# A change to a kernel

A Trainium2 kernel in raw Bass. Each change is traced through the code before it is run; then its result is given, and at the end why.

## The inputs

The reference program's inputs, by name, type and shape:

~~~text
dense_ctx: float32 [2048, 16]
ids: int32 [2048, 39]
tbl_0: float32 [1250, 16]
tbl_1: float32 [1250, 16]
tbl_2: float32 [125000, 16]
tbl_3: float32 [1250, 16]
tbl_4: float32 [1000, 16]
tbl_5: float32 [1250, 16]
tbl_6: float32 [125000, 16]
tbl_7: float32 [12500, 16]
tbl_8: float32 [125000, 16]
tbl_9: float32 [1000, 16]
tbl_10: float32 [1250, 16]
tbl_11: float32 [125000, 16]
tbl_12: float32 [125000, 16]
tbl_13: float32 [1000, 16]
tbl_14: float32 [1000, 16]
tbl_15: float32 [1000, 16]
tbl_16: float32 [1000, 16]
tbl_17: float32 [125000, 16]
tbl_18: float32 [1000, 16]
tbl_19: float32 [1250, 16]
tbl_20: float32 [1000, 16]
tbl_21: float32 [1250, 16]
tbl_22: float32 [12500, 16]
tbl_23: float32 [1000, 16]
tbl_24: float32 [1000, 16]
tbl_25: float32 [125000, 16]
tbl_26: float32 [12500, 16]
tbl_27: float32 [12500, 16]
tbl_28: float32 [1250, 16]
tbl_29: float32 [125000, 16]
tbl_30: float32 [1000, 16]
tbl_31: float32 [1250, 16]
tbl_32: float32 [1250, 16]
tbl_33: float32 [12500, 16]
tbl_34: float32 [1000, 16]
tbl_35: float32 [1000, 16]
tbl_36: float32 [12500, 16]
tbl_37: float32 [12500, 16]
tbl_38: float32 [12500, 16]
W_top1: float32 [272, 512]
b_top1: float32 [512]
W_top2: float32 [512, 256]
b_top2: float32 [256]
W_top3: float32 [256, 1]
L0_rec_W0: float32 [128, 1521, 1]
L0_rec_W1: float32 [128, 4992, 1]
~~~

## The kernel

This version passes the check below. Lines that stand in the diff are not repeated here, as marked.

~~~python
import numpy as np
import concourse.bass as bass
from concourse import mybir
from contextlib import ExitStack
F32 = mybir.dt.float32
F32R = mybir.dt.float32r
BF16 = mybir.dt.bfloat16
I32 = mybir.dt.int32
ALU = mybir.AluOpType
ACT = mybir.ActivationFunctionType
P = 128
F = 39
D = 16
B = 2048
NT = B // P
HID = 128
DG = 4
CH = D // DG
NCOL = DG * P
NB = 8
NG = P // NB
FX = F + 1
FULL = 6
PT = FULL + 1
REST = 12
HH, LH, HL = 0, 32, 64
RROWS = HL + REST
SLOTS = CH * PT
# ... lines 29 to 40 stand in the diff
    left = [-1] * P
    for start in (HH, LH, HL):
        left[start:start + REST] = base
    others = [f for f in range(REST, F) for _ in range(3)] + list(range(REST, REST + P - 3 * F))
    for r in range(P):
        if left[r] < 0:
            left[r] = others.pop(0)
    room = [FULL * left.count(f) + (1 if f < REST else 0) for f in range(F)]
    held = [[] for _ in range(F)]
    def move(pair, f, seen):
        seen.add(f)
        if len(held[f]) < room[f]:
            held[f].append(pair)
            return True
        for n, other in enumerate(held[f]):
            if other[0] == other[1]:
                continue
            to = other[0] if other[1] == f else other[1]
            if to in seen:
                continue
            held[f][n] = pair
            if move(other, to, seen):
                return True
            held[f][n] = other
        return False
    for i in range(F):
        for j in range(i, F):
            assert move((i, j), i, set()) or move((i, j), j, set())
    right = [[-1] * P for _ in range(PT)]
    def second(f):
        i, j = held[f].pop(0)
        return j if i == f else i
    for n, f in enumerate(base):
        for start in (HH, LH, HL):
            right[FULL][start + n] = held[f][0][0] if held[f][0][1] == f else held[f][0][1]
        held[f].pop(0)
    for t in range(FULL):
        for r in range(P):
            right[t][r] = second(left[r])
    return left, right
# ... lines 81 to 87 stand in the diff
            return ctx.enter_context(nc.sbuf_tensor(name, shape, dt))
        def sem(name):
            return ctx.enter_context(nc.semaphore(name))
# ... lines 91 to 129 stand in the diff
        turn = bank[6]
        turnb = turn[:, :].bitcast(BF16)
        gl = bank[7]
# ... lines 133 to 138 stand in the diff
        idx_ready = [sem(f"idx_ready{s}") for s in range(2)]
        gathered = [sem(f"gathered{s}") for s in range(2)]
        gathers_begun = sem("gathers_begun")
        part_h, part_r, part_m, part_l = sem("part_h"), sem("part_r"), sem("part_m"), sem("part_l")
        xt_filled, xt_drained = sem("xt_filled"), sem("xt_drained")
        x1_filled, x1_drained = sem("x1_filled"), sem("x1_drained")
        ht_filled, ht_drained = sem("ht_filled"), sem("ht_drained")
        left_filled, left_drained = sem("left_filled"), sem("left_drained")
        right_filled = sem("right_filled")
        z_done, zh_done, zl_done, z_used = sem("z_done"), sem("zh_done"), sem("zl_done"), sem("z_used")
        h_filled, h_drained = sem("h_filled"), sem("h_drained")
        xb_done = sem("xb_done")
        g_filled, g_drained = sem("g_filled"), sem("g_drained")
        l2_filled, l2_drained = sem("l2_filled"), sem("l2_drained")
# ... lines 153 to 159 stand in the diff
            with engine.Fori(1, NT // 2 - 1) as i:
                for n in (2, 3):
                    tile(2 * i + n % 2, i, n)
            for n in (NT - 2, NT - 1, NT, NT + 1):
                tile(n, n // 2, n)
        def rows(j):
            return RROWS if j == FULL else P
        def buffer_free(engine, chunk, j):
            if j == FULL:
# ... lines 169 to 174 stand in the diff
            ids_v = ids.rearrange("(t p) f -> t p f", p=P)
            for s in range(2):
# ... lines 177 to 201 stand in the diff
            def gather(s):
                for f in range(F):
                    nc.gpsimd.indirect_dma_start(
                        out=X[:, s, f * D:(f + 1) * D], out_offset=None, in_=tables[f],
                        in_offset=bass.IndirectOffsetOnAxis(ap=idx[:, s, f:f + 1], axis=0),
                    ).then_inc(gathered[s], 16)
            for s in range(2):
                pool.wait_ge(idx_ready[s], 16)
                gather(s)
# ... lines 211 to 356 stand in the diff
                        low(t, k - ZL_LAG)
# ... lines 358 to 368 stand in the diff
            def turn_x(t, n, part):
                for d in range(8 * part, 8 * part + 8):
                    last = nc.tensor.transpose(turnb[0:NSPLIT, (d % 8) * P:(d % 8 + 1) * P],
                                               X3[:, d, :, :].rearrange("p s f -> p (s f)"), IDB[:, :])
                last.then_inc(xt_filled, 1)
            def select_left(c, cc, n):
                MM(ring[1][:, :], SEL[:, PT, :], XT[:, n % 2, :, DG * cc:DG * cc + DG],
                   start=True, stop=True).then_inc(left_filled, 1)
            def select_right(t, n, k):
                c, j = k // PT, k % PT
                MM(ring[BANK[j]][0:rows(j), :], SEL[:, j, 0:rows(j)],
                   XT[:, n % 2, :, DG * c:DG * c + DG],
                   start=True, stop=True).then_inc(right_filled, 1)
            def layer1(t, k):
                c, j = k // PT, k % PT
                s = k % PT
                pe.wait_ge(zl_done, SLOTS * t + k + 1)
                if j == 0:
                    at_least(pe, h_drained, CH * t + c - 1)
                out = acc[c % 2][:, :]
                if j == FULL:
                    MM(out, W0H[0:RROWS, j, :], ZH[0:RROWS, s, :], start=False, stop=True).then_inc(h_filled, 1)
                else:
                    MM(out, W0H[:, j, :], ZH[:, s, :], start=(j == 0), stop=False)
                    MM(out, W0H[:, j, :], ZL[:, s, :], start=False, stop=False)
                    MM(out, W0L[:, j, :], ZH[:, s, :], start=False, stop=False).then_inc(z_used, 1)
            pe.wait_ge(part_l, 1)
            pe.wait_ge(s_cst, 3)
            turn_x(0, 0, 0)
            pe.wait_ge(xt_drained, 1)
            turn_x(0, 0, 1)
# ... lines 400 to 405 stand in the diff
                    item = SLOTS * t + k
                    C = CH * t + c
                    if n < NT:
                        if j == 5 and (c < CH - 1 or n < NT - 1):
                            at_least(pe, z_done, PT * C + 2)
                            if c == 1:
                                pe.wait_ge(xt_drained, 2 * t + 2)
                            if c == CH - 1:
                                pe.wait_ge(xt_drained, 2 * t + 3)
                                select_left(C + 1, 0, n + 1)
                            else:
                                select_left(C + 1, c + 1, n)
                        if j == 1:
                            pe.wait_ge(left_drained, C + 1)
                        else:
                            at_least(pe, z_done, PT * C + FREE[j])
                        select_right(t, n, k)
                    if n < NT and k >= L1_LAG:
                        layer1(t, k - L1_LAG)
                    if 1 <= n <= NT and k < L1_LAG:
                        layer1(t - 1, k - L1_LAG + SLOTS)
                    if 2 <= n and k < L2_SLOTS:
                        if k == 0:
                            pe.wait_ge(g_drained, NG * (t - 1))
                        for f in range(L2_PER * k, min(L2_PER * k + L2_PER, F)):
# ... lines 431 to 507 stand in the diff
    import concourse.bacc as bacc
    from concourse.bass_utils import run_bass_kernel_spmd
    left, right = pair_tables()
    arrays = {}
    def lay(name, a):
        arrays[name] = np.ascontiguousarray(a)
    lay("ids", inputs["ids"])
    for f in range(F):
        lay(f"tbl_{f}", inputs[f"tbl_{f}"])
    wanted = np.full((PT + 2, P), -1)
    wanted[:PT] = right
    wanted[PT] = left
    wanted[PT + 1, :F] = np.arange(F)
# ... lines 521 to 527 stand in the diff
    ll = np.broadcast_to(np.array(left), (PT, P))
    rr = np.array(right)
    li = np.where(rr < 0, F, ll)
    ri = np.where(rr < 0, F, rr)
    lay("w0a", pad[:, li, ri].transpose(2, 1, 0).reshape(P, -1))
    same = li == ri
    lay("w0b", pad[:, np.where(same, F, ri), np.where(same, F, li)].transpose(2, 1, 0).reshape(P, -1))
    lay("w1t", np.asarray(inputs["L0_rec_W1"]).reshape(HID, F, HID).transpose(2, 1, 0).reshape(HID, F * HID))
    lay("wt1", inputs["W_top1"])
    lay("wt2", inputs["W_top2"])
    lay("wt3", np.asarray(inputs["W_top3"]).reshape(TOP2 // P, P).T)
    lay("b1", np.asarray(inputs["b_top1"]).reshape(TOP1 // P, P).T)
    lay("b2", np.asarray(inputs["b_top2"]).reshape(TOP2 // P, P).T)
    lay("denset", np.asarray(inputs["dense_ctx"]).T)
    nc = bacc.Bacc("TRN2", target_bir_lowering=False, num_devices=1)
# ... lines 543 to 549 stand in the diff
~~~

## The check

Each version is built for the chip and then run in the instruction-level simulator with its race detector on. The run must end, and the outputs must be finite and agree with the reference within bounds. A version can fail by a data race, a semaphore race, a deadlock, NaN or inf, wrong values, a read of memory that it has not written, or a refusal by the build. The simulator fills memory that was never written with NaN and refuses most reads of bytes that still belong to an earlier tile.

## Change 1, to the kernel above

~~~diff
--- before.py
+++ after.py
@@ -29,12 +29,15 @@
 L1_LAG = 4
 ZL_LAG = 2
 NZ = 4
+UNITS = 7
 NSPLIT = 3 * F
 TOP1, TOP2 = 512, 256
 DENSE = 16
 BC = 512
 XT_A, X1_A, XT_B, X1_B = 24, 25, 26, 27
-HT0, G0 = 5, 9
+HT_AT, G0 = (7, 11, 15, 19), 9
+SPLIT, MLP0 = 21, 6
+DROWS = HL + DENSE
 L2_SLOTS, L2_PER = 8, 5
 def pair_tables():
     base = list(range(REST))
@@ -81,7 +84,7 @@
 def at_least(engine, semaphore, value):
     if not isinstance(value, int) or value > 0:
         engine.wait_ge(semaphore, value)
-def dlrm(nc, ids, tables, sel, ident, mask, w0a, w0b, w1t, wt1, b1, wt2, b2, wt3, denset, y):
+def dlrm(nc, ids, tables, sel, ident, w0a, w0b, w1t, wt1, b1, wt2, b2, wt3, denset, y):
     ctx = ExitStack()
     with ctx:
         def sb(name, shape, dt=F32):
@@ -91,39 +94,46 @@
         idx = sb("idx", [P, 2, F], I32)
         X = sb("X", [P, 2, F * D])
         X3 = sb("X3", [P, D, 3, F], BF16)
-        R1 = sb("R1", [P, D, F])
         XT = sb("XT", [NSPLIT, 2, P, D], BF16)
         LEFT = sb("LEFT", [P, 2, NCOL])
         Z = sb("Z", [P, NZ, NCOL])
         ZH = sb("ZH", [P, PT, NCOL], F32R)
         ZL = sb("ZL", [P, PT, NCOL], F32R)
-        H = sb("H", [P, P, D])
-        HT = sb("HT", [P, NG, HID])
-        X1 = sb("X1", [P, NG, FX])
-        XB = sb("XB", [P, NG, FX, NB])
+        H = sb("H", [P, 2, P, D])
+        HTH = sb("HTH", [P, 2, 4, HID], F32R)
+        HTL = sb("HTL", [P, 2, 4, HID], F32R)
+        X1H = sb("X1H", [P, NG, FX], F32R)
+        X1L = sb("X1L", [P, NG, FX], F32R)
+        XBH = sb("XBH", [P, NB, NG, FX], F32R)
+        XBL = sb("XBL", [P, NB, NG, FX], F32R)
         G = sb("G", [P, FX, P])
-        W0H = sb("W0H", [P, PT, HID], F32R)
-        W0L = sb("W0L", [P, PT, HID], F32R)
+        W0H = sb("W0H", [P, PT + 1, HID], F32R)
+        W0L = sb("W0L", [P, PT + 1, HID], F32R)
         W1 = sb("W1", [P, F, HID])
         WT1 = sb("WT1", [P, 2, TOP1])
-        WT1D = sb("WT1D", [DENSE, TOP1])
-        WT2 = sb("WT2", [P, TOP1 // P, TOP2])
+        WTD = sb("WTD", [DROWS, TOP1], F32R)
+        WT2H = sb("WT2H", [P, TOP1 // P, TOP2], F32R)
+        WT2L = sb("WT2L", [P, TOP1 // P, TOP2], F32R)
         WT3 = sb("WT3", [P, TOP2 // P])
         B1 = sb("B1", [P, TOP1 // P])
         B2 = sb("B2", [P, TOP2 // P])
         ZT = sb("ZT", [P, 2, B])
-        DT = sb("DT", [DENSE, B])
         SEL = sb("SEL", [NSPLIT, PT + 1, P], BF16)
         SELX = sb("SELX", [NSPLIT, FX], BF16)
         IDF = sb("IDF", [P, P])
         IDB = sb("IDB", [P, P], BF16)
-        MASK = sb("MASK", [P, NB])
-        YS = sb("YS", [1, B])
         SELF = G[0:NSPLIT, 0:PT + 2, :]
-        W0A = XB[:, 0:3, :, :].rearrange("p g f b -> p (g f b)")[:, 0:PT * HID]
-        W0B = XB[:, 3:6, :, :].rearrange("p g f b -> p (g f b)")[:, 0:PT * HID]
-        M1 = ctx.enter_context(nc.sbuf_tensor("M1", [P, TOP1 // P, BC], F32))
-        M2 = ctx.enter_context(nc.sbuf_tensor("M2", [P, TOP2 // P, BC], F32))
+        W0S = G[:, 10:10 + 2 * PT, :].rearrange("p (o t) h -> p o t h", o=2)
+        WT2S = Z[:, 2:4, :].rearrange("p a (b m) -> p (a b) m", m=TOP2)
+        WTDS = LEFT[0:DROWS, 0, :]
+        ZTH, ZTL = ZH[:, 4:6, :], ZL[:, 4:6, :]
+        M1H, M1L = ZH[:, 0:4, :], ZL[:, 0:4, :]
+        M1 = Z[:, 2:4, :]
+        M2 = Z[:, 0:2, :]
+        DT = X1H[0:DROWS, :, :].rearrange("p g f -> p (g f)")[:, 0:BC]
+        WT1H = W0H[:, :, :].rearrange("p (q a) h -> p q (a h)", q=2)
+        WT1L = W0L[:, :, :].rearrange("p (q a) h -> p q (a h)", q=2)
+        YS = X[0:1, 0, 0:BC]
         bank = [ctx.enter_context(nc.psum_tensor(f"bank{n}", [P, NCOL], F32)) for n in range(8)]
         ring = bank[0:4]
         acc = bank[4:6]
@@ -133,6 +143,13 @@
         s_in = sem("constants_loaded")
         s_w = sem("weights_loaded")
         s_cst = sem("constants_ready")
+        s_zero = sem("buffers_zeroed")
+        s_top = sem("mlp_high_ready")
+        s_topl = sem("mlp_weights_ready")
+        s_dense = sem("dense_loaded")
+        zt_high, zt_low = sem("mlp_input_high"), sem("mlp_input_low")
+        m_high, m_low = sem("mlp_hidden_high"), sem("mlp_hidden_low")
+        x1_low, ht_low = sem("x1_low_done"), sem("ht_low_done")
         s_w0s = sem("w0_summed")
         s_w0h = sem("w0_high_ready")
         s_w0l = sem("w0_ready")
@@ -153,7 +170,7 @@
         out1_done = sem("out1_done")
         m_filled, m_drained = sem("mlp_filled"), sem("mlp_drained")
         s_y = sem("y_stored")
-        NCONST = 3
+        NCONST, NWEIGHT = 2, 11
         def walk(engine, tile):
             for n in (0, 1):
                 tile(n, n // 2, n)
@@ -169,6 +186,7 @@
                 at_least(engine, h_filled, chunk)
             else:
                 at_least(engine, z_used, FULL * chunk - FULL + j + 1)
+        print('left', nc.sbuf_bytes_remaining() if callable(nc.sbuf_bytes_remaining) else nc.sbuf_bytes_remaining)
         block = ctx.enter_context(nc.Block())
         @block.sync
         def _(sp):
@@ -177,25 +195,45 @@
                 sp.dma_start(idx[:, s, :], ids_v[s, :, :]).then_inc(idx_ready[s], 16)
             sp.dma_start(SELF, sel.rearrange("p (t m) -> p t m", m=P)).then_inc(s_in, 16)
             sp.dma_start(IDF[:, :], ident).then_inc(s_in, 16)
-            sp.dma_start(MASK[:, :], mask).then_inc(s_in, 16)
-            sp.dma_start(W0A, w0a).then_inc(s_w, 16)
-            sp.dma_start(W0B, w0b).then_inc(s_w, 16)
+            for o, w in enumerate((w0a, w0b)):
+                sp.dma_start(W0S[:, o, :, :], w.rearrange("p (t h) -> p t h", h=HID)).then_inc(s_w, 16)
             sp.dma_start(W1[:, :, :], w1t.rearrange("q (f h) -> q f h", h=HID)).then_inc(s_w, 16)
             sp.dma_start(WT1[:, :, :], wt1[0:2 * P, :].rearrange("(t p) m -> p t m", p=P)).then_inc(s_w, 16)
-            sp.dma_start(WT1D[:, :], wt1[2 * P:2 * P + DENSE, :]).then_inc(s_w, 16)
-            sp.dma_start(WT2[:, :, :], wt2.rearrange("(t p) m -> p t m", p=P)).then_inc(s_w, 16)
+            sp.dma_start(WT2S, wt2.rearrange("(t p) m -> p t m", p=P)).then_inc(s_w, 16)
+            sp.wait_ge(s_zero, 1)
+            for r in (HH, LH, HL):
+                sp.dma_start(WTDS[r:r + DENSE, :], wt1[2 * P:2 * P + DENSE, :]).then_inc(s_w, 16)
             sp.dma_start(WT3[:, :], wt3).then_inc(s_w, 16)
             sp.dma_start(B1[:, :], b1).then_inc(s_w, 16)
             sp.dma_start(B2[:, :], b2).then_inc(s_w, 16)
-            sp.dma_start(DT[:, :], denset).then_inc(s_w, 16)
-            with sp.Fori(1, NT // 2) as i:
+            def spread(t):
+                sp.wait_ge(x1_low, 2 * t + 2)
+                for XB, X1 in ((XBH, X1H), (XBL, X1L)):
+                    for b in range(NB):
+                        sp.dma_start(XB[D * b:D * b + D, b, :, :].bitcast(F32),
+                                     X1[D * b:D * b + D, :, :].bitcast(F32)).then_inc(xb_done, 16)
+            sp.wait_ge(s_zero, 5)
+            def store(c):
+                sp.wait_ge(m_drained, UNITS * (c + 1))
+                sp.dma_start(y[:, c * BC:(c + 1) * BC], YS).then_inc(s_y, 16)
+            with sp.Fori(0, NT // 2 - 1) as i:
                 for s in range(2):
-                    sp.wait_ge(gathered[s], i * (16 * F))
-                    sp.dma_start(idx[:, s, :], ids_v[bass.ds(2 * i + s, 1), :, :]
+                    sp.wait_ge(gathered[s], i * (16 * F) + 16 * F)
+                    sp.dma_start(idx[:, s, :], ids_v[bass.ds(2 * i + s + 2, 1), :, :]
                                  .rearrange("o p f -> (o p) f")).then_inc(idx_ready[s], 16)
+                    spread(2 * i + s)
+            for t in (NT - 2, NT - 1):
+                spread(t)
             for c in range(B // BC):
-                sp.wait_ge(m_drained, 7 * (c + 1))
-                sp.dma_start(y[:, c * BC:(c + 1) * BC], YS[0:1, c * BC:(c + 1) * BC]).then_inc(s_y, 16)
+                if c < 2:
+                    sp.wait_ge(z_done, SLOTS * NT)
+                else:
+                    sp.wait_ge(zt_low, 2 * c - 2)
+                for r in (HH, LH, HL):
+                    sp.dma_start(LEFT[r:r + DENSE, c % 2, :], denset[:, c * BC:(c + 1) * BC]).then_inc(s_dense, 16)
+                if c >= 1:
+                    store(c - 1)
+            store(B // BC - 1)
             sp.wait_ge(s_y, 16 * (B // BC))
         @block.gpsimd
         def _(pool):
@@ -211,146 +249,193 @@
             with pool.Fori(1, NT // 2) as i:
                 for s in range(2):
                     pool.wait_ge(idx_ready[s], 16 * i + 16)
-                    pool.wait_ge(part_r, 2 * i + s - 1)
+                    pool.wait_ge(part_l, 2 * i + s - 1)
                     pool.sem_inc(gathers_begun, 1)
                     gather(s)
         @block.scalar
         def _(act):
             A = nc.scalar.activation
-            act.wait_ge(s_in, 16 * NCONST)
-            A(SEL[:, :, :], SELF[:, 0:PT + 1, :], ACT.Copy).then_inc(s_cst, 1)
-            A(SELX[:, :], SELF[:, PT + 1, 0:FX], ACT.Copy).then_inc(s_cst, 1)
-            A(IDB[:, :], IDF[:, :], ACT.Copy).then_inc(s_cst, 1)
             def first_part(t, half, n):
                 act.wait_ge(gathered[n % 2], half * (16 * F) + 16 * F)
                 at_least(act, xt_filled, 2 * t)
                 A(X3[:, :, 0, :], X[:, n % 2, :].rearrange("p (f d) -> p d f", d=D), ACT.Copy).then_inc(part_h, 1)
             def second_part(t, n):
                 act.wait_ge(part_r, t + 1)
-                A(X3[:, :, 1, :], R1[:, :, :], ACT.Copy).then_inc(part_m, 1)
+                A(X3[:, :, 1, :], X[:, n % 2, :].rearrange("p (f d) -> p d f", d=D), ACT.Copy).then_inc(part_m, 1)
             def drain_xt(t, n, part):
                 act.wait_ge(xt_filled, 2 * t + part + 1)
                 A(XT[:, n % 2, :, 8 * part:8 * part + 8],
                   turnb[0:NSPLIT, :].rearrange("p (d b) -> p b d", b=P), ACT.Copy).then_inc(xt_drained, 1)
-            def drain_left(c, m):
-                act.wait_ge(left_filled, c + 1)
-                A(LEFT[:, m % 2, :], ring[1][:, :], ACT.Copy).then_inc(left_drained, 1)
+            def drain_left(chunk, cc):
+                act.wait_ge(left_filled, chunk + 1)
+                A(LEFT[:, cc % 2, :], ring[1][:, :], ACT.Copy).then_inc(left_drained, 1)
+            def drain_h(t, n, cc):
+                act.wait_ge(h_filled, CH * t + cc + 1)
+                A(H[:, n % 2, :, DG * cc:DG * cc + DG], acc[cc % 2][:, :].rearrange("p (b d) -> p b d", d=DG),
+                  ACT.Copy).then_inc(h_drained, 1)
+            def high_ht(t, q):
+                act.wait_ge(ht_filled, 4 * t + q + 1)
+                A(HTH[:, q % 2, :, :], turn[:, :].rearrange("p (g h) -> p g h", h=HID), ACT.Copy).then_inc(ht_drained, 1)
+            def drain_g(t, g):
+                act.wait_ge(g_filled, NG * t + g + 1)
+                A(G[:, :, NB * g:NB * g + NB], gl[:, 0:FX * NB].rearrange("p (b f) -> p f b", b=NB),
+                  ACT.Copy).then_inc(g_drained, 1)
+            def high_x1(t, part):
+                act.wait_ge(x1_filled, 2 * t + part + 1)
+                at_least(act, xb_done, 16 * 2 * NB * t)
+                A(X1H[:, 8 * part:8 * part + 8, 0:F],
+                  turn[:, 0:8 * FX].rearrange("p (g f) -> p g f", f=FX)[:, :, 0:F], ACT.Copy).then_inc(x1_drained, 1)
+            def mlp_input(c):
+                if c >= 1:
+                    act.wait_ge(m_filled, UNITS * (c - 1) + 4)
+                act.wait_ge(out1_done, 4 * c + 4)
+                act.wait_ge(l2_drained, 4 * c + 4)
+                if c == 0:
+                    A(WT1H, WT1[:, :, :], ACT.Copy).then_inc(s_top, 1)
+                A(ZTH, ZT[:, :, c * BC:(c + 1) * BC], ACT.Copy).then_inc(zt_high, 1)
+                act.wait_ge(s_dense, 48 * (c + 1))
+                if c == 0:
+                    act.wait_ge(xb_done, 16 * 2 * NB * NT)
+                A(DT, LEFT[0:DROWS, c % 2, :], ACT.Copy).then_inc(zt_high, 1)
+            def mlp(u):
+                c, m = u // UNITS, u % UNITS
+                act.wait_ge(m_filled, u + 1)
+                out = bank[u % 4][:, :]
+                if m < 4:
+                    at_least(act, m_low, 4 * c + m - 1)
+                    A(M1[:, m % 2, :], out, ACT.Relu, bias=B1[:, m:m + 1]).then_inc(m_drained, 1)
+                    act.wait_ge(m_drained, u + 1)
+                    A(M1H[:, m, :], M1[:, m % 2, :], ACT.Copy).then_inc(m_high, 1)
+                elif m < 6:
+                    A(M2[:, m - 4, :], out, ACT.Relu, bias=B2[:, m - 4:m - 3]).then_inc(m_drained, 1)
+                else:
+                    at_least(act, s_y, 16 * c)
+                    A(YS, out[0:1, :], ACT.Copy).then_inc(m_drained, 1)
+                if m == 4 and c < B // BC - 2:
+                    mlp_input(c + 1)
             def tile(t, half, n):
                 for k in range(SLOTS):
                     c, j = k // PT, k % PT
-                    item = SLOTS * t + k
+                    was = k - 1
+                    if n < NT and j == 5 and (c < CH - 1 or n < NT - 1):
+                        drain_left(CH * t + c + 1, c + 1)
+                    if 1 <= n <= NT:
+                        if k == 0:
+                            high_x1(t - 1, 1)
+                        if k == L1_LAG:
+                            drain_h(t - 1, n - 1, CH - 1)
+                        if was in HT_AT:
+                            high_ht(t - 1, HT_AT.index(was))
+                        if G0 <= was < G0 + NG:
+                            drain_g(t - 1, was - G0)
                     if n < NT:
-                        if j == 5 and (c < CH - 1 or n < NT - 1):
-                            drain_left(CH * t + c + 1, c + 1)
-                        act.wait_ge(z_done, item + 1)
-                        buffer_free(act, CH * t + c, j)
-                        A(ZH[0:rows(j), k % PT, :], Z[0:rows(j), k % NZ, :], ACT.Copy).then_inc(zh_done, 1)
-                    for cc in range(CH):
-                        if (PT * cc + PT - 1 + L1_LAG + 1) % SLOTS == k:
-                            own = PT * cc + PT - 1 + L1_LAG + 1 < SLOTS
-                            if (n < NT) if own else (1 <= n <= NT):
-                                chunk = CH * (t if own else t - 1) + cc
-                                act.wait_ge(h_filled, chunk + 1)
-                                A(H[:, :, DG * cc:DG * cc + DG], acc[cc % 2][:, :].rearrange("p (b d) -> p b d", d=DG),
-                                  ACT.Copy).then_inc(h_drained, 1)
-                    if 1 <= n <= NT:
-                        if k < NB:
-                            if k == 0:
-                                act.wait_ge(x1_drained, 2 * t)
-                            A(XB[:, :, 0:F, k], X1[:, :, 0:F], ACT.Copy, scale=MASK[:, k:k + 1]).then_inc(xb_done, 1)
-                        if HT0 <= k < HT0 + 4:
-                            q = k - HT0
-                            act.wait_ge(ht_filled, 4 * (t - 1) + q + 1)
-                            A(HT[:, 4 * q:4 * q + 4, :], turn[:, :].rearrange("p (g h) -> p g h", h=HID),
-                              ACT.Copy).then_inc(ht_drained, 1)
+                        for cc in range(CH - 1):
+                            if k == PT * (cc + 1) + L1_LAG:
+                                drain_h(t, n, cc)
+                        if was == X1_A:
+                            high_x1(t, 0)
+                    if n < NT - 1:
+                        if k == SPLIT:
+                            first_part(t + 1, half + n % 2, n + 1)
+                        if k == SPLIT + 1:
+                            second_part(t + 1, n + 1)
+                        if was in (XT_A, XT_B):
+                            drain_xt(t + 1, n + 1, int(was == XT_B))
                     if 2 <= n and k == 0:
                         act.wait_ge(g_drained, NG * (t - 1))
                         A(ZT[:, 0, bass.ds((t - 2) * P, P)], G[:, F, :], ACT.Copy).then_inc(out1_done, 1)
                     if 2 <= n and k == L2_SLOTS:
                         act.wait_ge(l2_filled, t - 1)
-                        act.wait_ge(out1_done, t - 1)
                         A(ZT[:, 1, bass.ds((t - 2) * P, P)], gl[:, 0:P], ACT.Copy).then_inc(l2_drained, 1)
-                    if 1 <= n <= NT and G0 <= k < G0 + NG:
-                        g = k - G0
-                        act.wait_ge(g_filled, NG * (t - 1) + g + 1)
-                        A(G[:, :, NB * g:NB * g + NB], gl[:, 0:FX * NB].rearrange("p (f b) -> p f b", b=NB),
-                          ACT.Copy).then_inc(g_drained, 1)
-                    if n < NT - 1:
-                        if k == 21:
-                            first_part(t + 1, half + n % 2, n + 1)
-                        if k == 22:
-                            second_part(t + 1, n + 1)
-                        if k in (XT_A, XT_B):
-                            drain_xt(t + 1, n + 1, int(k == XT_B))
-                    if n < NT and k in (X1_A, X1_B):
-                        part = int(k == X1_B)
-                        act.wait_ge(x1_filled, 2 * t + part + 1)
-                        if part == 0:
-                            at_least(act, xb_done, NB * t)
-                        A(X1[:, 8 * part:8 * part + 8, :], turn[:, 0:8 * FX].rearrange("p (g f) -> p g f", f=FX),
-                          ACT.Copy).then_inc(x1_drained, 1)
+                    if n < NT:
+                        act.wait_ge(z_done, SLOTS * t + k + 1)
+                        buffer_free(act, CH * t + c, j)
+                        A(ZH[0:rows(j), j, :], Z[0:rows(j), k % NZ, :], ACT.Copy).then_inc(zh_done, 1)
+                    if n == NT and k == MLP0 - 1:
+                        mlp_input(0)
+                    if n == NT and MLP0 <= was < MLP0 + 3 * UNITS:
+                        mlp(was - MLP0)
+            act.wait_ge(s_in, 16 * NCONST)
+            A(SEL[:, :, :], SELF[:, 0:PT + 1, :], ACT.Copy).then_inc(s_cst, 1)
+            A(SELX[:, :], SELF[:, PT + 1, 0:FX], ACT.Copy).then_inc(s_cst, 1)
+            A(IDB[:, :], IDF[:, :], ACT.Copy).then_inc(s_cst, 1)
+            act.wait_ge(s_w, 16 * NWEIGHT)
+            A(WT2H[:, :, :], WT2S, ACT.Copy).then_inc(s_top, 1)
+            A(WTD[:, :], WTDS, ACT.Copy).then_inc(s_top, 1)
+            act.wait_ge(s_w0s, 1)
+            A(W0H[:, 0:PT, :], W0S[:, 0, :, :], ACT.Copy).then_inc(s_w0h, 1)
             first_part(0, 0, 0)
             second_part(0, 0)
-            act.wait_ge(s_w0s, 1)
-            A(W0H[:, :, :], W0A.rearrange("p (t h) -> p t h", h=HID), ACT.Copy).then_inc(s_w0h, 1)
             drain_xt(0, 0, 0)
             drain_xt(0, 0, 1)
+            act.wait_ge(s_topl, 2)
             drain_left(0, 0)
-            act.wait_ge(s_w0l, 2)
-            for g in range(NG):
-                A(XB[:, g, F, :], MASK[:, :], ACT.Copy).then_inc(s_w0h, 1)
             walk(act, tile)
-            u = 0
-            for c in range(B // BC):
-                for m in range(TOP1 // P):
-                    u += 1
-                    act.wait_ge(m_filled, u)
-                    A(M1[:, m, :], bank[(u - 1) % 4][:, :], ACT.Relu, bias=B1[:, m:m + 1]).then_inc(m_drained, 1)
-                for m in range(TOP2 // P):
-                    u += 1
-                    act.wait_ge(m_filled, u)
-                    A(M2[:, m, :], bank[(u - 1) % 4][:, :], ACT.Relu, bias=B2[:, m:m + 1]).then_inc(m_drained, 1)
-                u += 1
-                act.wait_ge(m_filled, u)
-                A(YS[0:1, c * BC:(c + 1) * BC], bank[(u - 1) % 4][0:1, :], ACT.Copy).then_inc(m_drained, 1)
+            mlp_input(B // BC - 1)
+            for u in range(3 * UNITS, 4 * UNITS):
+                mlp(u)
         @block.vector
         def _(dve):
             TT = nc.vector.tensor_tensor
-            def remainders(t, n):
+            def first_rest(t, n):
                 dve.wait_ge(part_h, t + 1)
-                TT(R1[:, :, :], X[:, n % 2, :].rearrange("p (f d) -> p d f", d=D), X3[:, :, 0, :],
-                   ALU.subtract).then_inc(part_r, 1)
+                x = X[:, n % 2, :].rearrange("p (f d) -> p d f", d=D)
+                TT(x, x, X3[:, :, 0, :], ALU.subtract).then_inc(part_r, 1)
             def last_part(t, n):
                 dve.wait_ge(part_m, t + 1)
-                TT(X3[:, :, 2, :], R1[:, :, :], X3[:, :, 1, :], ALU.subtract).then_inc(part_l, 1)
+                TT(X3[:, :, 2, :], X[:, n % 2, :].rearrange("p (f d) -> p d f", d=D), X3[:, :, 1, :],
+                   ALU.subtract).then_inc(part_l, 1)
             def low(t, k):
-                item = SLOTS * t + k
-                dve.wait_ge(zh_done, item + 1)
-                s = k % PT
-                buffer_free(dve, CH * t + k // PT, s)
-                if k % PT == FULL:
+                j = k % PT
+                dve.wait_ge(zh_done, SLOTS * t + k + 1)
+                buffer_free(dve, CH * t + k // PT, j)
+                if j == FULL:
                     r = slice(LH, LH + REST)
-                    TT(ZH[r, s, :], Z[r, k % NZ, :], ZH[r, s, :].bitcast(F32), ALU.subtract).then_inc(zl_done, 1)
+                    TT(ZH[r, j, :], Z[r, k % NZ, :], ZH[r, j, :].bitcast(F32), ALU.subtract).then_inc(zl_done, 1)
                 else:
-                    TT(ZL[:, s, :], Z[:, k % NZ, :], ZH[:, s, :].bitcast(F32), ALU.subtract).then_inc(zl_done, 1)
-            remainders(0, 0)
-            last_part(0, 0)
-            dve.wait_ge(s_w, 160)
-            TT(W0A, W0A, W0B, ALU.add).then_inc(s_w0s, 1)
-            dve.wait_ge(s_w0h, 1)
-            TT(W0L[:, :, :], W0A.rearrange("p (t h) -> p t h", h=HID), W0H[:, :, :].bitcast(F32),
-               ALU.subtract).then_inc(s_w0l, 1)
-            dve.wait_ge(s_w0l, 1)
-            nc.vector.tensor_copy(W0H[HL:HL + REST, FULL, :], W0L[HL:HL + REST, FULL, :].bitcast(F32)).then_inc(s_w0l, 1)
+                    TT(ZL[:, j, :], Z[:, k % NZ, :], ZH[:, j, :].bitcast(F32), ALU.subtract).then_inc(zl_done, 1)
+            def low_ht(t, q):
+                dve.wait_ge(ht_drained, 4 * t + q + 1)
+                TT(HTL[:, q % 2, :, :], turn[:, :].rearrange("p (g h) -> p g h", h=HID),
+                   HTH[:, q % 2, :, :].bitcast(F32), ALU.subtract).then_inc(ht_low, 1)
+            def low_x1(t, part):
+                dve.wait_ge(x1_drained, 2 * t + part + 1)
+                gs = slice(8 * part, 8 * part + 8)
+                TT(X1L[:, gs, 0:F], turn[:, 0:8 * FX].rearrange("p (g f) -> p g f", f=FX)[:, :, 0:F],
+                   X1H[:, gs, 0:F].bitcast(F32), ALU.subtract).then_inc(x1_low, 1)
+            def mlp_input(c):
+                if c == 0:
+                    dve.wait_ge(h_filled, CH * NT)
+                    dve.wait_ge(s_top, 3)
+                    TT(WT1L, WT1[:, :, :], WT1H.bitcast(F32), ALU.subtract).then_inc(s_topl, 1)
+                dve.wait_ge(zt_high, 2 * c + 1)
+                TT(ZTL, ZT[:, :, c * BC:(c + 1) * BC], ZTH.bitcast(F32), ALU.subtract).then_inc(zt_low, 1)
+                dve.wait_ge(zt_high, 2 * c + 2)
+                r = slice(LH, LH + DENSE)
+                TT(DT[r, :], LEFT[r, c % 2, :], DT[r, :].bitcast(F32), ALU.subtract).then_inc(zt_low, 1)
+            def mlp(u):
+                c, m = u // UNITS, u % UNITS
+                if m < 4:
+                    dve.wait_ge(m_high, 4 * c + m + 1)
+                    TT(M1L[:, m, :], M1[:, m % 2, :], M1H[:, m, :].bitcast(F32), ALU.subtract).then_inc(m_low, 1)
+                if m == 4 and c < B // BC - 2:
+                    mlp_input(c + 1)
             def tile(t, half, n):
                 for k in range(SLOTS):
                     c, j = k // PT, k % PT
-                    item = SLOTS * t + k
+                    was = k - 1
+                    if 1 <= n <= NT:
+                        if k == 0:
+                            low_x1(t - 1, 1)
+                        if was in HT_AT:
+                            low_ht(t - 1, HT_AT.index(was))
+                    if n < NT and was == X1_A:
+                        low_x1(t, 0)
                     if n < NT:
                         if j == 0:
                             dve.wait_ge(left_drained, CH * t + c + 1)
-                        dve.wait_ge(right_filled, item + 1)
-                        at_least(dve, zl_done, item + 1 - NZ)
+                        dve.wait_ge(right_filled, SLOTS * t + k + 1)
+                        at_least(dve, zl_done, SLOTS * t + k + 1 - NZ)
                         TT(Z[0:rows(j), k % NZ, :], LEFT[0:rows(j), c % 2, :], ring[BANK[j]][0:rows(j), :],
                            ALU.mult).then_inc(z_done, 1)
                     if n < NT and k >= ZL_LAG:
@@ -358,11 +443,36 @@
                     if 1 <= n <= NT and k < ZL_LAG:
                         low(t - 1, k - ZL_LAG + SLOTS)
                     if n < NT - 1:
-                        if k == 21:
-                            remainders(t + 1, n + 1)
-                        if k == 22:
+                        if k == SPLIT:
+                            first_rest(t + 1, n + 1)
+                        if k == SPLIT + 1:
                             last_part(t + 1, n + 1)
+                    if n == NT and k == MLP0 - 1:
+                        mlp_input(0)
+                    if n == NT and MLP0 <= was < MLP0 + 3 * UNITS:
+                        mlp(was - MLP0)
+            nc.vector.memset(WTDS, 0.0).then_inc(s_zero, 1)
+            nc.vector.memset(XBH[:, :, :, :].bitcast(F32), 0.0).then_inc(s_zero, 1)
+            nc.vector.memset(XBL[:, :, :, :].bitcast(F32), 0.0).then_inc(s_zero, 1)
+            nc.vector.memset(X1H[:, :, F:FX].bitcast(F32), 1.0).then_inc(s_zero, 1)
+            nc.vector.memset(X1L[:, :, F:FX].bitcast(F32), 0.0).then_inc(s_zero, 1)
+            dve.wait_ge(s_w, 16 * NWEIGHT)
+            TT(W0S[:, 0, :, :], W0S[:, 0, :, :], W0S[:, 1, :, :], ALU.add).then_inc(s_w0s, 1)
+            dve.wait_ge(s_top, 2)
+            TT(WT2L[:, :, :], WT2S, WT2H[:, :, :].bitcast(F32), ALU.subtract).then_inc(s_topl, 1)
+            r = slice(HL, HL + DENSE)
+            TT(WTD[r, :], WTDS[r, :], WTD[r, :].bitcast(F32), ALU.subtract).then_inc(s_topl, 1)
+            dve.wait_ge(s_w0h, 1)
+            TT(W0L[:, 0:PT, :], W0S[:, 0, :, :], W0H[:, 0:PT, :].bitcast(F32), ALU.subtract).then_inc(s_w0l, 1)
+            dve.wait_ge(s_w0l, 1)
+            r = slice(HL, HL + REST)
+            nc.vector.tensor_copy(W0H[r, FULL, :], W0L[r, FULL, :].bitcast(F32)).then_inc(s_w0l, 1)
+            first_rest(0, 0)
+            last_part(0, 0)
             walk(dve, tile)
+            mlp_input(B // BC - 1)
+            for u in range(3 * UNITS, 4 * UNITS):
+                mlp(u)
         @block.tensor
         def _(pe):
             MM = nc.tensor.matmul
@@ -400,6 +510,36 @@
             pe.wait_ge(xt_drained, 1)
             select_left(0, 0, 0)
             pe.wait_ge(s_w0l, 2)
+            pe.wait_ge(s_w, 16 * NWEIGHT)
+            def mlp(u):
+                c, m = u // UNITS, u % UNITS
+                cols = slice(c * BC, (c + 1) * BC)
+                at_least(pe, m_drained, u - 3)
+                out = bank[u % 4][:, :]
+                if m < 4:
+                    ms = slice(m * P, (m + 1) * P)
+                    if m == 0:
+                        pe.wait_ge(s_topl, 3)
+                        pe.wait_ge(zt_low, 2 * c + 2)
+                    for q in range(2):
+                        MM(out, WT1H[:, q, ms], ZTH[:, q, :], start=(q == 0), stop=False)
+                        MM(out, WT1H[:, q, ms], ZTL[:, q, :], start=False, stop=False)
+                        MM(out, WT1L[:, q, ms], ZTH[:, q, :], start=False, stop=False)
+                    MM(out, WTD[:, ms], DT, start=False, stop=True).then_inc(m_filled, 1)
+                elif m < 6:
+                    ms = slice((m - 4) * P, (m - 3) * P)
+                    for q in range(TOP1 // P):
+                        if m == 4:
+                            pe.wait_ge(m_low, 4 * c + q + 1)
+                        MM(out, WT2H[:, q, ms], M1H[:, q, :], start=(q == 0), stop=False)
+                        MM(out, WT2H[:, q, ms], M1L[:, q, :], start=False, stop=False)
+                        last = MM(out, WT2L[:, q, ms], M1H[:, q, :], start=False, stop=(q == TOP1 // P - 1))
+                    last.then_inc(m_filled, 1)
+                else:
+                    pe.wait_ge(m_drained, UNITS * c + 6)
+                    for q in range(TOP2 // P):
+                        last = MM(out[0:1, :], WT3[:, q:q + 1], M2[:, q, :], start=(q == 0), stop=(q == 1))
+                    last.then_inc(m_filled, 1)
             def tile(t, half, n):
                 for k in range(SLOTS):
                     c, j = k // PT, k % PT
@@ -431,77 +571,59 @@
                             last = MM(gl[:, 0:P], W1[:, f, :], G[:, f, :], start=(f == 0), stop=(f == F - 1))
                         if k == L2_SLOTS - 1:
                             last.then_inc(l2_filled, 1)
-                    if 1 <= n <= NT and HT0 <= k < HT0 + 4:
-                        q = k - HT0
+                    if 1 <= n <= NT and k in HT_AT:
+                        q = HT_AT.index(k)
                         if q == 0:
                             pe.wait_ge(h_drained, CH * t)
-                            pe.wait_ge(x1_drained, 2 * t)
+                            pe.wait_ge(x1_low, 2 * t)
                         else:
-                            pe.wait_ge(ht_drained, 4 * (t - 1) + q)
+                            pe.wait_ge(ht_low, 4 * (t - 1) + q)
                         for g in range(4 * q, 4 * q + 4):
                             last = nc.tensor.transpose(turn[:, (g % 4) * HID:(g % 4 + 1) * HID],
-                                                       H[:, NB * g:NB * g + NB, :].rearrange("p b d -> p (b d)"), IDF[:, :])
+                                                       H[:, (n - 1) % 2, NB * g:NB * g + NB, :].rearrange("p b d -> p (b d)"), IDF[:, :])
                         last.then_inc(ht_filled, 1)
                     if 1 <= n <= NT and G0 <= k < G0 + NG:
                         g = k - G0
                         if g % 4 == 0:
-                            pe.wait_ge(ht_drained, 4 * (t - 1) + g // 4 + 1)
+                            pe.wait_ge(ht_low, 4 * (t - 1) + g // 4 + 1)
                         if g == 0:
-                            pe.wait_ge(xb_done, NB * t)
-                            pe.wait_ge(s_w0h, 1 + NG)
+                            pe.wait_ge(xb_done, 16 * 2 * NB * t)
                             at_least(pe, l2_drained, t - 1)
                         else:
                             pe.wait_ge(g_drained, NG * (t - 1) + g)
-                        MM(gl[:, 0:FX * NB], HT[:, g, :], XB[:, g, :, :].rearrange("p f b -> p (f b)"),
-                           start=True, stop=True).then_inc(g_filled, 1)
+                        hs, out = (slice(None), g // 4 % 2, g % 4), gl[:, 0:FX * NB]
+                        MM(out, HTH[hs], XBH[:, :, g, :], start=True, stop=False)
+                        MM(out, HTH[hs], XBL[:, :, g, :], start=False, stop=False)
+                        MM(out, HTL[hs], XBH[:, :, g, :], start=False, stop=True).then_inc(g_filled, 1)
                     if n < NT - 1 and k in (XT_A, XT_B):
                         if k == XT_A:
                             pe.wait_ge(part_l, t + 2)
                             if n > 0:
-                                pe.wait_ge(ht_drained, 4 * t)
+                                pe.wait_ge(ht_low, 4 * t)
                             else:
                                 pe.wait_ge(xt_drained, 2)
                         else:
-                            pe.wait_ge(x1_drained, 2 * t + 1)
+                            pe.wait_ge(x1_low, 2 * t + 1)
                         turn_x(t + 1, n + 1, int(k == XT_B))
                     if n < NT and k in (X1_A, X1_B):
                         part = int(k == X1_B)
                         if n < NT - 1:
                             pe.wait_ge(xt_drained, 2 * t + 3 + part)
                         elif part:
-                            pe.wait_ge(x1_drained, 2 * t + 1)
+                            pe.wait_ge(x1_low, 2 * t + 1)
                         else:
-                            pe.wait_ge(ht_drained, 4 * t)
+                            pe.wait_ge(ht_low, 4 * t)
                         for g in range(8 * part, 8 * part + 8):
                             last = MM(turn[:, (g % 8) * FX:(g % 8 + 1) * FX], XT[:, n % 2, NB * g:NB * g + NB, :].rearrange("p b d -> p (b d)"),
                                       SELX[:, :], start=True, stop=True)
                         last.then_inc(x1_filled, 1)
+                    if n == NT and MLP0 <= k < MLP0 + 3 * UNITS:
+                        if k == MLP0:
+                            pe.wait_ge(z_done, SLOTS * NT)
+                        mlp(k - MLP0)
             walk(pe, tile)
-            pe.wait_ge(s_w, 160)
-            pe.wait_ge(l2_drained, NT)
-            u = 0
-            for c in range(B // BC):
-                cols = slice(c * BC, (c + 1) * BC)
-                for m in range(TOP1 // P):
-                    at_least(pe, m_drained, u - 3)
-                    ms = slice(m * P, (m + 1) * P)
-                    out = bank[u % 4][:, :]
-                    MM(out, WT1[:, 0, ms], ZT[:, 0, cols], start=True, stop=False)
-                    MM(out, WT1[:, 1, ms], ZT[:, 1, cols], start=False, stop=False)
-                    MM(out, WT1D[:, ms], DT[:, cols], start=False, stop=True).then_inc(m_filled, 1)
-                    u += 1
-                for m in range(TOP2 // P):
-                    pe.wait_ge(m_drained, 7 * c + 4)
-                    ms = slice(m * P, (m + 1) * P)
-                    for q in range(TOP1 // P):
-                        last = MM(bank[u % 4][:, :], WT2[:, q, ms], M1[:, q, :], start=(q == 0), stop=(q == TOP1 // P - 1))
-                    last.then_inc(m_filled, 1)
-                    u += 1
-                pe.wait_ge(m_drained, 7 * c + 6)
-                for q in range(TOP2 // P):
-                    last = MM(bank[u % 4][0:1, :], WT3[:, q:q + 1], M2[:, q, :], start=(q == 0), stop=(q == 1))
-                last.then_inc(m_filled, 1)
-                u += 1
+            for u in range(3 * UNITS, 4 * UNITS):
+                mlp(u)
 BANK = [0, 1, 2, 3, 0, 2, 3]
 FREE = [-2, 0, -1, 0, 1, 3, 4]
 def kernel(**inputs):
@@ -521,7 +643,6 @@
     sel = (np.arange(NSPLIT)[:, None, None] % F == wanted[None]).astype(np.float32)
     lay("sel", sel.reshape(NSPLIT, -1))
     lay("ident", np.eye(P, dtype=np.float32))
-    lay("mask", (np.arange(P)[:, None] // D == np.arange(NB)[None]).astype(np.float32))
     w0 = np.asarray(inputs["L0_rec_W0"]).reshape(HID, F, F)
     pad = np.zeros((HID, F + 1, F + 1), w0.dtype)
     pad[:, :F, :F] = w0
@@ -543,7 +664,7 @@
     ap = {k: nc.dram_tensor(k, a.shape, mybir.dt.from_np(a.dtype), kind="ExternalInput").ap()
           for k, a in arrays.items()}
     y = nc.dram_tensor("y", (1, B), F32, kind="ExternalOutput").ap()
-    dlrm(nc, ap["ids"], [ap[f"tbl_{f}"] for f in range(F)], ap["sel"], ap["ident"], ap["mask"],
+    dlrm(nc, ap["ids"], [ap[f"tbl_{f}"] for f in range(F)], ap["sel"], ap["ident"],
          ap["w0a"], ap["w0b"], ap["w1t"], ap["wt1"], ap["b1"], ap["wt2"], ap["b2"], ap["wt3"], ap["denset"], y)
     out = run_bass_kernel_spmd(nc, [arrays], core_ids=[0]).results[0]["y"]
     return out.reshape(B, 1)
~~~

### Trace

1. Hunks in order.
- Constants: `UNITS`, `HT_AT`, `SPLIT`, `MLP0`, `DROWS` = 80.
- `mask` is dropped.
- SBUF: `R1`, `DT`, `WT1D`, `MASK`, `YS` and the own buffers of `M1`/`M2` go. `H` doubles. High/low pairs come for HT, X1, XB, WT2. Aliases appear over `G`, `Z`, `LEFT`, `ZH`, `ZL`, `X1H`, `W0H`, `W0L`, `X`.
- New semaphores, among them `s_zero`, `s_top`, `s_topl`, `s_dense`, `zt_*`, `m_*`, `x1_low`, `ht_low`. A print is added.
- SP: weight loads, `spread`, dense loads, stores.
- Pool waits on `part_l`.
- ACT, DVE and PE: in-place splitting, fp32r G products, MLP interleaved in tile NT on banks 0-3.

2. Space, bytes per partition. idx 312, X 4992, X3 3744, XT 8192, LEFT 4096, Z 8192, ZH and ZL 28672, H 16384, HTH/HTL 8192, X1H/X1L 5120, XBH/XBL 40960, G 20480, W0H/W0L 8192, W1 19968, WT1 4096, WTD 2048, WT2H/WT2L 8192, WT3/B1/B2 32, ZT 16384, SEL 2048, SELX 80, IDF 512, IDB 256. The total is 211144. The Trainium skill's SBUF page gives about 208 KiB usable, 212992. About 1.8 KB remain, so it fits unless padding is unusual.

3. Load counts. `s_in` gets 2 DMAs, matching NCONST. `s_w` gets w0a, w0b, W1, WT1, WT2S, three WTDS pieces, WT3, B1, B2 = 11, matching NWEIGHT. All waits on both ask for the full total, so any mix of completions is harmless. `WTDS` is zeroed before its DMAs by `sp.wait_ge(s_zero, 1)`.

4. Start-up aliases. `WTDS` lies in `LEFT` slot 0; ACT reads it for `WTD`, DVE subtracts after `s_top` 2, and `drain_left(0, 0)` waits `s_topl` 2. `WT2S` is Z slots 2-3; DVE writes Z only after its own WT2L step, itself after `s_top` 2, and after its wait on `left_drained` 1, which ACT sends after `s_topl` 2. `W0S` is G rows 10-23, clear of `SELF` rows 0-8; `drain_g` follows PE work that waited `s_w0l` 2. These are ordered.

5. X in place. ACT reads for part_h, DVE overwrites after it, ACT reads after `part_r`, DVE reads after `part_m`. The gather for tile 2i+s waits `part_l` 2i+s-1, which covers tile t-2, the last user of the slot. Ordered.

6. `spread`. Tile t issues 16 DMAs, 256 on `xb_done`. Can tile t+1's DMAs meet a wait meant for tile t? At n, k=9 PE waits 256n. Tile n's DMAs need `x1_low` 2n+2, which comes after PE's k=27 product in pass n. So no later increments are outstanding, and XBH is not overwritten while PE reads it. ACT's `high_x1` asks 256t before `x1_low` can advance. The zero blocks and the 1.0 column are ready by `s_zero` 5. Layout (b f) agrees with the new `drain_g` rearrange. The DMAs write fp32r tensors through an fp32 bitcast; the Trainium skill does not say whether a builder refuses this for matmul operands.

7. Turn bank. q=0 at k=7 waits `x1_low` 2t; later q wait `ht_low`; XT_A waits `ht_low` 4t, X1_A waits `xt_drained`, XT_B waits `x1_low` 2t+1. After an HT or X1 fill ACT then DVE read in turn, and PE returns only after DVE; after an XT fill ACT alone reads, and PE returns on `xt_drained`. HTH slot 0 is rewritten after k=15, whereas its products end at k=12. No bank conflict.

8. MLP weights. ACT writes `WT1H` over W0H at n=16, k=5, after `drain_h` at k=4 waited the last `h_filled`. DVE waits `h_filled` CH*NT = 64 before WT1L. `DT` over X1H waits `xb_done` 4096. In WTD rows 16-31 and 48-63 are zero, against finite stale LEFT values, giving 0.

9. MLP progress. PE unit 0 at k=6 needs `zt_low` 2, from inputs prepared at k=5. Unit 4 at k=10 needs `m_low` 4, from ACT and DVE at their k=10, whose `drain_g` needs only PE k=9. Unit 6 needs `m_drained` 6, from ACT k=12. Unit 20 ends at k=26, ACT at k=27. M1 slot reuse waits `m_low` 4c+m-1, right for two slots. Bank reuse waits u-3, right for four banks. No cycle is seen.

10. Dense loads on SP. For c=0: `sp.wait_ge(z_done, SLOTS * NT)`, then three DMAs to LEFT slot 0, each `.then_inc(s_dense, 16)`. No store follows, since c>=1 is false. For c=1 the same wait on `z_done` 448 is already met, so three DMAs into slot 1 go out at once on the same `s_dense`. `store(0)` comes only afterwards. Six DMAs, 96 increments, are in flight together.
ACT's `mlp_input(0)` waits `act.wait_ge(s_dense, 48 * (c + 1))` = 48. Does something force those 48 to be slot 0's? SP queue order does not: the Trainium skill's DMA page states that completion is not FIFO per issuing engine, and that two in-flight DMAs sharing a semaphore can satisfy the earlier count with the later one's completions. No wait but the one on `z_done`, already met, lies between the c=0 and c=1 issues. ACT may therefore copy LEFT slot 0 into `DT` before rows have landed.

11. Later dense trips. c=2 is issued after `store(0)` waited `m_drained` 7, and waits `zt_low` 2. By then `mlp_input(1)`, made at unit 4, has consumed 96. c=3 follows `store(1)` at `m_drained` 14, after `mlp_input(2)` at unit 11. Those trips are separated; only the first pair overlaps.

12. `s_y`: store c is issued only once `m_drained` 7(c+1) is reached, and ACT's YS write waited `s_y` 16c before that. One outstanding store at a time, so it closes.

13. Weighing. The one fault found is the wait for 48 on `s_dense`, which increments of the c=1 DMAs can meet; it is in the order of issue on every run, and the detector looks for exactly this. The accompanying unordered read of LEFT slot 0 is the same fault seen as a data race, ranked second. A build refusal over the fp32 bitcast writes, or over space, is the remaining risk. The forecast is a semaphore race.

Verdict before the run: it fails with a semaphore race (chance of passing: 12 in 100).

### Result

The version failed with a semaphore race.

~~~text
SemaphoreRace: Activation (I-2004) waits for semaphore $106 dense_loaded >= 48, which can be met by SP (I-177) (incremented it to 16), SP (I-178) (incremented it to 32), SP (I-179) (incremented it to 48) and also by SP (I-181) (incremented it to 64), SP (I-182) (incremented it to 80), SP (I-183) (incremented it to 96): on hardware the wait may pass after either.
~~~

## Trying a fix

Step 10 found this: the Activation wait for `dense_loaded` >= 48 is `mlp_input(0)`; SP I-177 to I-179 are the c=0 loads, I-181 to I-183 the c=1 loads. SP has to wait for 48 before issuing the second three.

~~~diff
--- before.py
+++ after.py
@@ -230,4 +230,5 @@
                 else:
                     sp.wait_ge(zt_low, 2 * c - 2)
+                at_least(sp, s_dense, 48 * c)
                 for r in (HH, LH, HL):
                     sp.dma_start(LEFT[r:r + DENSE, c % 2, :], denset[:, c * BC:(c + 1) * BC]).then_inc(s_dense, 16)
~~~

Each later group is issued only after all `48 * c` earlier increments, so it is ordered after those that the waits for 48, 96 and 144 count. At c=0 `at_least` emits nothing. The added waits depend only on DMAs already issued, so no cycle arises, and no space is used. The remaining risk is a second fault hidden by the first, in the aliased buffers or the numbers; the recount finds none. Chance of passing: 80 in 100.

The patched version passed the check.

The run confirms the cause and the forecast; the patched version was not run on a chip. The patch cures the fault and keeps the change: `at_least(sp, s_dense, 48 * c)` orders the second set after the increments that ACT counts. It gives up the overlap of the first two sets of loads. At c = 2 and 3 it adds no order, because `m_drained` 7 and 14 already came after ACT's waits for 96 and 144.

## Why change 1 failed

The rule is in the message and on the Trainium skill's DMA page: completion is not FIFO per issuing engine, so a later DMA's increments can fill an earlier count. Where a wait counts DMA increments, as here, an increment that it did not count is safe only when ordered after the wait or after the increments it counted.

Before the change the dense input was one load into `DT`, counted on `s_w`, whose waits asked for the full 160, so no later load could stand in for it.

By the DMA page a chip could be harmed: ACT could copy rows of `LEFT` slot 0 into `DT` before they land, giving stale dense inputs and wrong values (not run).

The trace in hindsight. The trace's forecast was right, and by the real cause. Step 10 decided it; step 11, which confines the overlap to the first pair, holds. The space total of 211144 bytes, 11 weight DMAs and 4096 on `xb_done` recount correctly. The patched version settles the open doubts on space and on DMAs writing fp32r tensors through a bitcast, as far as build and simulator go. No data race on `LEFT` slot 0, ranked second, was reported for the patched version.

To carry over. When loads share one semaphore and a wait counts only the earlier ones, check whether the later ones can be issued before that count has been waited for, by the consumer or by the issuing engine. Queue order on SP does not make the lower count belong to the earlier DMAs.
